# A change to a kernel

A Trainium2 kernel in raw Bass. Each change is traced through the code before it is run; then its result is given, and at the end why.

## The inputs

From the reference program:

~~~python
kernel_name = 'mk_conv_attn_hybrid_d2_conv_nchw256_r4_d4c63b'
~~~

The reference program's inputs, by name, type and shape:

~~~text
x: float32 [4, 64, 16, 16]
L0_conv_proj1_w: float32 [64, 64]
L0_conv_proj1_b: float32 [64]
L0_conv_conv0_w: float32 [64, 1, 5, 5]
L0_conv_conv0_b: float32 [64]
L0_conv_inproj_w: float32 [64, 64]
L0_conv_inproj_b: float32 [64]
L0_conv_dw_w: float32 [64, 1, 3, 3]
L0_conv_dw_b: float32 [64]
L0_conv_ln_g: float32 [64]
L0_conv_ln_b: float32 [64]
L0_conv_off_w: float32 [64, 144]
L0_conv_off_b: float32 [144]
L0_conv_mask_w: float32 [64, 72]
L0_conv_mask_b: float32 [72]
L0_conv_outproj_w: float32 [64, 64]
L0_conv_outproj_b: float32 [64]
L0_conv_conv_w: float32 [64, 64]
L0_conv_conv_b: float32 [64]
L0_conv_proj2_w: float32 [64, 64]
L0_conv_proj2_b: float32 [64]
L1_attn_att_w: float32 [192]
L1_attn_z_w: float32 [64, 128]
L1_attn_z_b: float32 [64]
L1_attn_r_w: float32 [64, 128]
L1_attn_r_b: float32 [64]
L1_attn_f_w: float32 [64, 128]
L1_attn_f_b: float32 [64]
L1_ffn_router_w: float32 [8, 64]
L1_ffn_w1: float32 [8, 64, 64]
L1_ffn_b1: float32 [8, 64]
L1_ffn_w2: float32 [8, 64, 64]
L1_ffn_b2: float32 [8, 64]
~~~

## The kernel

This version passes the check below. Parts that the changes do not touch are left out, as marked.

~~~python
import math
from contextlib import ExitStack
import concourse.bass as bass
from concourse import mybir
ALU = mybir.AluOpType
ACT = mybir.ActivationFunctionType
AX_X = mybir.AxisListType.X
F32 = mybir.dt.float32
BF16 = mybir.dt.bfloat16
I32 = mybir.dt.int32
P = 128
B, C, H, W = 4, 64, 16, 16
BL = 2
BH = B // BL
HW = H * W
N = BL * HW
IT = HW // P
G, GC, K3 = 8, 8, 3
NPT = K3 * K3
XL = 4
XQ = W // XL
XG = XL * G
VW = XL * C
OM = 3 * G * NPT
E = 8
EP = E // 2
# ... lines 27 to 33 left out
TILE = 32
TG = P // TILE
PE5, PE3 = 20, 9
AR = 3
# ... lines 38 to 42 left out
QB = 4
PARTS = 3
FIELDS = [
    ("proj1", P), ("w5", 25), ("w3", 9), ("b_proj1", 1), ("b_conv0", 1), ("b_dw", 1), ("g_ln", 1), ("b_ln", 1),
    ("eps", 1), ("one", 1), ("minus_one", 1), ("b_proj2", 1), ("b_outproj", 1), ("b_conv", 1), ("wb", 1), ("wc", 1),
    ("b_z", 1), ("b_r", 1), ("b_f", 1), ("b1", EP), ("later", 2), ("ident2", C),
    ("ident", P), ("wa", BH), ("center", P), ("mean", P),
    ("inproj", C), ("offmask", OM), ("b_row", C + OM),
    ("outproj_t", P), ("conv", P), ("proj2", P), ("proj2_t", P),
    ("zx", P), ("za", P), ("rx", P), ("ra", P), ("fx", P), ("fa", P),
    ("w1", EP * BH * P), ("w2", EP * C), ("router", BH * E), ("b2", C), ("pick", EP * P), ("rank", E),
    ("base", 2 * NPT * XL), ("grid", W),
]
COL = {}
_at = 0
for _name, _width in FIELDS:
    COL[_name] = (_at, _width)
    _at += _width
NCOL = _at
CUTS = [0, COL["ident"][0], COL["inproj"][0], COL["outproj_t"][0], COL["w1"][0], NCOL]
def conv_attn_moe(nc, A_x, A_w, v_dram, out):
    ctx = ExitStack()
    with ctx:
        def sb(name, shape, dt=F32):
            return ctx.enter_context(nc.sbuf_tensor(name, shape, dt))
        def sem(name):
            return ctx.enter_context(nc.semaphore(name))
        wts = sb("wts", [P, NCOL])
        def w(name, a=0, b=None, p0=0, p1=P):
            at, width = COL[name]
            return wts[p0:p1, at + a:at + (width if b is None else b)]
        def half(bh):
            return bh * 64, bh * 64 + 64
        x_in = sb("x_in", [P, BL, HW])
        ones = sb("ones", [PARTS, 3, P], BF16)
        idle = sb("idle", [P, 512], BF16)
        ident4 = sb("ident4", [P, TILE])
        center4 = sb("center4", [P, 2, C])
        cenh = sb("cenh", [P, P])
        w_oc = sb("w_oc", [P, P])
# ... lines 83 to 95 stand in the diff
        h_dense = sb("h_dense", [P, BL, VWX, H, XQ])
        b_dwc = sb("b_dwc", [P, 1])
        ln_room = sb("ln_room", [P, 4 * BL, HW])
        sq, lnv, rstd, xn = (ln_room[:, i * BL:(i + 1) * BL, :] for i in range(4))
        x1 = sb("x1", [P, BL, HW])
        v_tok = sb("v_tok", [P, BL, CELLS])
        v_win = sb("v_win", [P, BL, K5, CELLS])
        past = sb("past", [P, BL, 2 * NPT * XG])
        minus_ident = sb("minus_ident", [P, P])
        lmax = sb("lmax", [P, BL, XG])
        lsub = sb("lsub", [P, BL, NPT, XG])
        prob = sb("prob", [P, BL, NPT * XG])
        psum_p = sb("psum_p", [P, BL, XG])
        rsum = sb("rsum", [P, BL, XG])
        near_hat = sb("near_hat", [P, BL, NPT * XG])
        o_abs = sb("o_abs", [P, BL, 2 * NPT * XG])
        a5_rows_sb = sb("a5_rows_sb", [P, BL, len(POOLED), K5 * XG])
        over_sum = sb("over_sum", [P, BL])
        far = sb("far", [1, BL], I32)
        ym = sb("ym", [P, BL, K3, NPT * XG])
        terms = sb("terms", [P, BL, K3, K3, NPT * XG])
        diag_room = terms[:, :, :, :, :].rearrange("p b x y c -> p (b x y c)")
        diag5 = diag_room[:, 0:PE5 * TILE].rearrange("p (k n) -> p k n", k=PE5)
        diag3 = diag_room[:, PE5 * TILE:(PE5 + PE3) * TILE].rearrange("p (k n) -> p k n", k=PE3)
        prod = sb("prod", [P, BL, K5, K5, VW])
        tap_room = prod[:, :, :, :, :].rearrange("p b y x c -> p b (y x c)")
        by_tap5 = tap_room[:, :, 0:TG * HW].rearrange("p b (r n) -> p b r n", r=TG)
        by_tap3 = tap_room[:, :, TG * HW:2 * TG * HW].rearrange("p b (r n) -> p b r n", r=TG)
        samp = sb("samp", [P, BL, VW])
        samp_t = sb("samp_t", [P, BL, HW])
        by_slab = ln_room[:, :, :].rearrange("p (b r) n -> p b r n", b=BL)
        zu = sb("zu", [P, BL, HW])
        xb = sb("xb", [P, BL, HW])
        s_pos = sb("s_pos", [P, BL, 2, NPT * XG])
        s_hy = sb("s_hy", [P, NPT * XG])
        s_hx = sb("s_hx", [P, NPT * XG])
        s_min = sb("s_min", [P, NPT * XG])
# ... lines 133 to 163 left out
        rx_ = late(HW)
        fz_ = late(HW)
        gsum = late(HW)
        sq2 = late(HW)
        lnv2 = late(HW)
        rstd2 = late(HW)
        sq3 = late(HW)
        lnv3 = late(HW, place="terms")
        rstd3 = late(HW, place="terms")
        x2 = late(HW, place="terms")
        h_act = prod[:, :, :, :, :].rearrange("p b y x c -> p b (y x c)")[:, :, 0:EP * BH * HW].rearrange(
            "p b (e n) -> p b e n", e=EP)
        h_cmb = late(2, BH * HW)
        res = sb("res", [P, BL, HW])
        smax = sb("smax", [P, BL, IT, BH])
        a_col = sb("a_col", [P, BL, IT, BH])
        a_max = sb("a_max", [P, BL, IT, BH])
        nbias = sb("nbias", [P, BL, IT, BH])
        prsum = sb("prsum", [P, BL, IT, BH])
        prinv = sb("prinv", [P, BL, IT, BH])
        NT = IT * BH
        rmax = sb("rmax", [P, BL, NT])
        rsub = sb("rsub", [P, BL, NT, E])
        r1 = sb("r1", [P, BL, NT, E])
        k1 = sb("k1", [P, BL, NT])
        p1 = sb("p1", [P, BL, NT, E])
        rest = sb("rest", [P, BL, NT, E])
        m2 = sb("m2", [P, BL, NT])
        e2 = sb("e2", [P, BL, NT, E])
        r2 = sb("r2", [P, BL, NT, E])
        k2 = sb("k2", [P, BL, NT])
        p2 = sb("p2", [P, BL, NT, E])
        both = sb("both", [P, BL, NT, E])
        apart = sb("apart", [P, BL, NT, E])
        gap = sb("gap", [P, BL, NT])
        lead = sb("lead", [P, BL, NT])
        tilt = sb("tilt", [P, BL, NT, E])
# ... lines 201 to 208 stand in the diff
        x_loaded = sem("x_loaded")
        pads_zero = sem("pads_zero")
        zeros_set = sem("zeros_set")
        edges_cleared = sem("edges_cleared")
        ones_set = sem("ones_set")
        idle_set = sem("idle_set")
        diag5_set = sem("diag5_set")
        ident4_set = sem("ident4_set")
        center4_cleared = sem("center4_cleared")
        center4_set = sem("center4_set")
        diag3_set = sem("diag3_set")
        cenh_set = sem("cenh_set")
# ... lines 221 to 226 stand in the diff
        acc5_step = sem("acc5_step")
        taps5_done = sem("taps5_done")
        taps3_done = sem("taps3_done")
        out5_act = sem("out5_act")
        out5_dve = sem("out5_dve")
        out3_act = sem("out3_act")
        out3_dve = sem("out3_dve")
        xb_ready = sem("xb_ready")
        conv5_done = sem("conv5_done")
        h_ready = sem("h_ready")
        h_copied = sem("h_copied")
        halo_copied = sem("halo_copied")
        combos_done = sem("combos_done")
        combos_copied = sem("combos_copied")
        d1_done = sem("d1_done")
        v_done = sem("v_done")
        v_copied = sem("v_copied")
        sq1_done = sem("sq1_done")
        var1_done = sem("var1_done")
        ln1_done = sem("ln1_done")
        rstd1_done = sem("rstd1_done")
        xn_done = sem("xn_done")
        x1_done = sem("x1_done")
        off_done = sem("off_done")
        abs_y_done = sem("abs_y_done")
        mask_done = sem("mask_done")
        abs_done = sem("abs_done")
        near_x_done = sem("near_x_done")
        off_saved = [sem("off_x_saved"), sem("off_y_saved")]
        minus_ident_set = sem("minus_ident_set")
        near_term_done = sem("near_term_done")
        lmax_done = sem("lmax_done")
        lsub_done = sem("lsub_done")
        prob_done = sem("prob_done")
        psum_done = sem("psum_done")
        a5_copied = sem("a5_copied")
        pool_prod_done = sem("pool_prod_done")
# ... lines 264 to 327 left out
        combT_done = sem("combT_done")
        combT_copied = sem("combT_copied")
        hid_done = sem("hid_done")
        gelu_done = sem("gelu_done")
        spread_done = sem("spread_done")
        hcmb_done = sem("hcmb_done")
# ... lines 334 to 344 left out
        def edge_rows(bh, dy):
            p0, p1_ = half(bh)
            n = abs(dy - K5 // 2) * XQ
            return (p0, p0 + n) if dy < K5 // 2 else (p1_ - n, p1_)
        def inner_rows(bh, dy):
            p0, p1_ = half(bh)
            n = abs(dy - K5 // 2) * XQ
            return (p0 + n, p1_) if dy < K5 // 2 else (p0, p1_ - n)
        def window(bl, dy):
            row = v_tok[:, bl, 0:VW] if dy == K5 // 2 else v_win[:, bl, dy, 0:VW]
            return bass.AP(row.tensor, row.offset, [list(row.ap[0]), [C, K5], [GC, XG], [1, GC]])
        def tokens(tile, bl, bh, xl):
            p0, p1_ = half(bh)
            return tile[p0:p1_, bl, xl * 64:xl * 64 + 64]
        def row_group(r):
            return r * TILE, r * TILE + TILE
        def tap5_out(r, t):
            o0, o1 = row_group(t)
            return ps[o0:o1, r, :].rearrange("p (b y x) -> p b y x", b=BL, y=H)
        def tap3_out(bl, r, t):
            o0, o1 = row_group(t)
            return grid(ps[o0:o1, QB * (1 - bl) + r, 0:HW])
        def tap5_banks(bl, first, last):
            return ps[:, first:last, bl * HW:(bl + 1) * HW]
        def tap3_banks(bl, first, last):
            at = QB * (1 - bl)
            return ps[:, at + first:at + last, 0:HW]
        def h_ps(bl):
            return ps[:, (QB, 0)[bl], (HW, 0)[bl]:(HW, 0)[bl] + HW]
        def d1_ps(bl):
            return bank(1 - bl, 1)[:, 0:HW]
        def var1_ps(bl):
            return bank(1 - bl, 1)[:, HW:2 * HW]
        def hid_out(bl, ep, bh):
            at = ep % 2 * HW
            return bank(bl, bh)[:, at:at + HW]
        def hid_in(bl, ep):
            at = ep % 2 * HW
            return ps[:, bl * QB:bl * QB + BH, at:at + HW]
# ... lines 384 to 390 stand in the diff
        def slab_pair(bl, half_):
            first = SLAB_BANKS[2 * half_]
            return ps[:, first:first + 2, bl * VW:(bl + 1) * VW]
        def close_ps(bl):
            return bank(bl, 0)[:, 0:VW]
        def turned_ps(bl):
            return bank(bl, 0)[:, HW:2 * HW]
        def om_ps(bl, kind):
            return bank(bl, (3, 2, 1)[kind])[:, 0:NPT * XG]
        def off_ps(bl, axis):
            return om_ps(bl, axis)
        def msk_ps(bl):
            return om_ps(bl, 2)
        def points(ap):
            return ap.rearrange("p (q x g) -> p q x g", x=XL, g=G)
        def a5_rows(bl, first, last):
            i, at = (0, first) if first < AR else (1, first - AR)
            return bank(bl, i)[:, at * K5 * XG:(at + last - first) * K5 * XG].rearrange(
                "p (y x c) -> p y x c", x=K5, c=XG)
        block = ctx.enter_context(nc.Block())
        @block.sync
        def _(sp):
            sp.dma_start(x_in[:, :, :], A_x).then_inc(x_loaded, 16)
            for i in (1, 3):
                sp.dma_start(wts[:, CUTS[i]:CUTS[i + 1]], A_w[:, CUTS[i]:CUTS[i + 1]]).then_inc(w_loaded[i], 16)
            sp.wait_ge(zeros_set, 1)
            for dy in FETCHED:
                for bh in range(BH):
                    e0, e1 = edge_rows(bh, dy)
# ... lines 420 to 425 stand in the diff
                    for bh in range(BH):
                        d0, d1_ = inner_rows(bh, dy)
                        s0 = d0 + (dy - K5 // 2) * XQ
                        sp.dma_start(v_win[d0:d1_, bl, dy, :], v_tok[s0:s0 + d1_ - d0, bl, :]).then_inc(
                            (v_above if dy < K5 // 2 else v_below)[bl], 16)
            for bl in range(BL):
                for bh in range(BH):
                    p0, p1_ = half(bh)
                    inside = v_blocks[BL * bh + bl, :, 2:2 + H, :].rearrange("q y n -> y q n")
                    sp.dma_start(inside, v_tok[p0:p1_, bl, :]).then_inc(v_stored[bl], 16)
            for bl in range(BL):
                sp.wait_ge(v_stored[bl], 16 * BH)
            for bl in range(BL):
                sp.wait_ge(res_done, bl + 1)
                sp.dma_start(out[:, bl * HW:(bl + 1) * HW], res[:, bl, :]).then_inc(out_stored, 16)
            sp.wait_ge(out_stored, 16 * BL)
        @block.gpsimd
        def _(pool):
            g = nc.gpsimd
            g.memset(upad[:, :, :, :], 0.0).then_inc(pads_zero, 1)
            g.memset(ones[:, :, :], 1.0).then_inc(ones_set, 1)
            pool.wait_ge(ones_set, 1)
            g.memset(ones[:, 1, 0:P:XQ], 0.0).then_inc(ones_set, 1)
            g.memset(ones[:, 2, XQ - 1:P:XQ], 0.0).then_inc(ones_set, 1)
            g.memset(h_dense[:, :, :, :, :], 0.0).then_inc(ones_set, 1)
            g.memset(hpad[:, :, :, :], 0.0).then_inc(pads_zero, 1)
            g.memset(zeros[:, :], 0.0).then_inc(zeros_set, 1)
            g.memset(center4[:, :, :], -1.0 / C).then_inc(center4_cleared, 1)
            pool.wait_ge(w_loaded[0], 16)
            pool.wait_ge(w_loaded[1], 16)
            pool.wait_ge(ident4_set, 1)
            g.tensor_tensor(diag3[:, :, :], ident4[:, :].unsqueeze(1).broadcast_to([P, PE3, TILE]),
                            w("w3", 0, PE3).unsqueeze(2).broadcast_to([P, PE3, TILE]), ALU.mult).then_inc(diag3_set, 1)
            pool.wait_ge(center4_cleared, 1)
            blocks = center4[:, :, :].rearrange("p i c -> p (i c)")
            own = bass.AP(blocks.tensor, blocks.offset, [list(blocks.ap[0]), [C + TILE, 2], [1, TILE]])
            g.tensor_scalar(own, ident4[:, :].unsqueeze(1).broadcast_to([P, 2, TILE]), -1.0 / C, None,
                            ALU.add).then_inc(center4_set, 1)
            for i, name in enumerate(("b_r", "b_f")):
                g.tensor_scalar(half_rf[:, i:i + 1], w(name), 0.5, None, ALU.mult).then_inc(half_set, 1)
            g.tensor_scalar(minus_ident[:, :], w("ident"), -1.0, None, ALU.mult).then_inc(minus_ident_set, 1)
            g.tensor_scalar(cenh[:, :], w("center"), 0.5, None, ALU.mult).then_inc(cenh_set, 1)
            g.tensor_scalar(xb[:, :, :], x_in[:, :, :], w("b_proj2"), None, ALU.add).then_inc(xb_ready, 1)
            pool.wait_ge(w_loaded[2], 16)
            left = w("b_row", p1=PARTS)
            for i in range(PARTS - 1):
                if i:
                    pool.wait_ge(b_row_step, 3 * i)
                g.tensor_copy(b_row_part[:, i, :], left).then_inc(b_row_step, 1)
                pool.wait_ge(b_row_step, 3 * i + 1)
                g.tensor_scalar(b_row_rest[:, i, :], b_row_part[:, i, :], w("later", i, i + 1, 0, PARTS), None,
                                ALU.mult).then_inc(b_row_step, 1)
                pool.wait_ge(b_row_step, 3 * i + 2)
                g.tensor_tensor(b_row_rest[:, i, :], b_row_rest[:, i, :], left, ALU.add).then_inc(b_row_step, 1)
                left = b_row_rest[:, i, :]
# ... lines 481 to 488 stand in the diff
                    pool.wait_ge(b2_step, 2 * i)
                g.tensor_copy(b2_parts[:, i, :], left).then_inc(b2_step, 1)
                if i < PARTS - 1:
                    pool.wait_ge(b2_step, 2 * i + 1)
                    g.tensor_tensor(b2_rest[:, i, :], left, b2_parts[:, i, :], ALU.subtract).then_inc(b2_step, 1)
                    left = b2_rest[:, i, :]
            pool.wait_ge(ones_set, 4)
            for bl in range(BL):
                pool.wait_ge(h_ready, bl + 1)
                rows = hpad[:, bl, 1:1 + H, 1:1 + W].rearrange("p y (q x) -> p x y q", x=XL)
                g.tensor_copy(h_dense[:, bl, 0:2, :, 1:XQ], rows[:, 2:4, :, 0:XQ - 1]).then_inc(halo_copied, 1)
                g.tensor_copy(h_dense[:, bl, 2 + XL:VWX, :, 0:XQ - 1], rows[:, 0:2, :, 1:XQ]).then_inc(halo_copied, 1)
            def products(bl, dy):
                pool.wait_ge(v_below[bl], 16 * BH * len(POOLED))
                pool.wait_ge(a5_copied, bl + 1)
                win = window(bl, dy)
                weights = a5_rows_sb[:, bl, dy - AR, :].rearrange("p (d x) -> p d x", d=K5)
                g.tensor_tensor(prod[:, bl, dy, :, :].rearrange("p d (x c) -> p d x c", c=GC), win,
                                weights.unsqueeze(3).broadcast_to([P, K5, XG, GC]),
                                ALU.mult).then_inc(pool_prod_done, 1)
            def near_terms(bl):
                pool.wait_ge(ym_done, K3 * (bl + 1))
                pool.wait_ge(near_x_done, bl + 1)
                g.tensor_tensor(terms[:, bl, 1, :, :], ym[:, bl, :, :],
                                near_hat[:, bl, :].unsqueeze(1).broadcast_to([P, K3, NPT * XG]),
                                ALU.mult).then_inc(near_term_done, 1)
            near_terms(0)
            near_terms(1)
            for bl in range(BL):
                for dy in POOLED:
                    products(bl, dy)
            for bl in range(BL):
                pool.wait_ge(far_set, bl + 1)
                is_far = pool.value_load(far[0:1, bl:bl + 1], min_val=0, max_val=1)
                with pool.If(is_far > 0):
                    pool.wait_ge(samp_done, bl + 1)
                    pool.wait_ge(v_stored[bl], 16 * BH)
# ... lines 526 to 534 left out
                    def hats(dst, axis, coordinate):
                        at = wts[:, bass.ds(g0 + coordinate, 1)].broadcast_to([P, NPT * XG])
                        g.tensor_tensor(dst, s_pos[:, bl, axis, :], at, ALU.subtract)
# ... lines 538 to 546 left out
                    with pool.Fori(0, H) as y:
                        for bh in range(BH):
                            p0, p1_ = half(bh)
                            row = v_blocks[BL * bh + bl].rearrange("q r n -> r q n")[bass.ds(y + 2, 1), :,
                                                                                     2 * C:2 * C + VW]
                            pool.dma_start(s_v[p0:p1_, :].rearrange("p (q n) -> p q n", q=XQ),
# ... lines 553 to 579 left out
            for bl in range(BL):
                pool.wait_ge(x2_done, bl + 1)
                pool.wait_ge(t2_done, bl + 1)
                pool.wait_ge(combT_copied, BL)
                g.tensor_tensor(base_out[:, bl, :], t2[:, bl, :], x2[:, bl, :], ALU.add).then_inc(base_done, 1)
        @block.scalar
        def _(act):
# ... lines 587 to 608 left out
            a.activation(router_c[:, :], bank(1, 3)[:, HW + P:HW + P + BH * E], ACT.Copy)
# ... lines 610 to 675 left out
            def softmax_exp(bl):
                act.wait_ge(nbias_done, bl + 1)
                for bh in range(BH):
                    for it in range(IT):
                        a.activation(pr[:, bl, bh * IT + it, :], bank(bl, bh)[:, it * HW:(it + 1) * HW], ACT.Exp,
                                     bias=nbias[:, bl, it, bh:bh + 1],
                                     accum_out=prsum[:, bl, it, bh:bh + 1]).then_inc(exp_done, 1)
# ... lines 683 to 734 left out
            for n in range(EP * BL):
                ep, bl = expert(n)
                act.wait_ge(hid_done, n // 2 + 1)
                a.activation(h_act[:, bl, ep, :].rearrange("p (b n) -> p b n", b=BH), hid_in(bl, ep), ACT.Gelu,
                             bias=w("b1", ep, ep + 1)).then_inc(gelu_done, 1)
        @block.vector
        def _(dve):
# ... lines 742 to 744 left out
            v.tensor_tensor(ident4[:, :], w("ident2", 0, TILE), w("ident2", TILE, C), ALU.add).then_inc(ident4_set, 1)
            dve.wait_ge(ident4_set, 1)
            v.tensor_tensor(diag5[:, :, :], ident4[:, :].unsqueeze(1).broadcast_to([P, PE5, TILE]),
                            w("w5", 0, PE5).unsqueeze(2).broadcast_to([P, PE5, TILE]), ALU.mult).then_inc(diag5_set, 1)
            def taps(bl, first, side, acc, padded, weights, bias, step):
                for n, k in enumerate(range(first, side * side)):
# ... lines 751 to 754 left out
                    else:
                        dve.wait_ge(step, bl * (side * side - first) + n)
# ... lines 757 to 877 left out
            def inverse_rows(bl):
                for bh in range(BH):
# ... lines 880 to 882 left out
                    for it in range(IT):
                        v.tensor_scalar(pr[:, bl, bh * IT + it, :], pr[:, bl, bh * IT + it, :],
                                        prinv[:, bl, it, bh:bh + 1], None, ALU.mult).then_inc(norm_done, 1)
# ... lines 886 to 952 left out
            def over_e(t, bl):
                return t[:, bl, :].unsqueeze(2).broadcast_to([P, NT, E])
            def logits(bl):
                return bank(bl, 2)[:, 0:NT * E].rearrange("p (t e) -> p t e", e=E)
            def rstd_tok(bl):
                return bank(bl, 2)[:, NT * E:NT * E + NT]
            steps = [0]
            rank = w("rank").unsqueeze(1).broadcast_to([P, NT, E])
            routed(lambda b: v.tensor_reduce(rmax[:, b, :], logits(b), AX_X, ALU.max), route_done)
            for bl in range(BL):
                dve.wait_ge(route_step[bl], 1)
                v.tensor_tensor(rsub[:, bl, :, :], logits(bl), over_e(rmax, bl), ALU.subtract).then_inc(rsub_done, 1)
            routed(lambda b: v.scalar_tensor_tensor(out=r1[:, b, :, :], in0=rsub[:, b, :, :], scalar=0.0, in1=rank,
                                                    op0=ALU.is_equal, op1=ALU.mult), rsub_done)
            routed(lambda b: v.tensor_reduce(k1[:, b, :], r1[:, b, :, :], AX_X, ALU.max))
            routed(lambda b: v.tensor_tensor(p1[:, b, :, :], rank, over_e(k1, b), ALU.is_equal))
            routed(lambda b: v.scalar_tensor_tensor(out=rest[:, b, :, :], in0=p1[:, b, :, :], scalar=-1e30,
                                                    in1=rsub[:, b, :, :], op0=ALU.mult, op1=ALU.add))
            routed(lambda b: v.tensor_reduce(m2[:, b, :], rest[:, b, :, :], AX_X, ALU.max))
            routed(lambda b: v.tensor_tensor(e2[:, b, :, :], rest[:, b, :, :], over_e(m2, b), ALU.is_equal))
            routed(lambda b: v.tensor_tensor(r2[:, b, :, :], e2[:, b, :, :], rank, ALU.mult))
            routed(lambda b: v.tensor_reduce(k2[:, b, :], r2[:, b, :, :], AX_X, ALU.max))
            routed(lambda b: v.tensor_tensor(p2[:, b, :, :], rank, over_e(k2, b), ALU.is_equal))
            routed(lambda b: v.tensor_tensor(both[:, b, :, :], p1[:, b, :, :], p2[:, b, :, :], ALU.add))
            routed(lambda b: v.tensor_tensor(apart[:, b, :, :], p1[:, b, :, :], p2[:, b, :, :], ALU.subtract))
            for bl in range(BL):
                normed3(bl)
                dve.wait_ge(rstd_turned, bl + 1)
                v.tensor_tensor(gap[:, bl, :], m2[:, bl, :], rstd_tok(bl), ALU.mult).then_inc(gap_done, 1)
            routed(lambda b: v.scalar_tensor_tensor(out=tilt[:, b, :, :], in0=apart[:, b, :, :], scalar=0.5,
                                                    in1=over_e(lead, b), op0=ALU.mult, op1=ALU.mult), lead_done)
            routed(lambda b: v.scalar_tensor_tensor(out=comb[:, b, :, :], in0=both[:, b, :, :], scalar=0.5,
                                                    in1=tilt[:, b, :, :], op0=ALU.mult, op1=ALU.add))
            routed(lambda b: v.tensor_copy(cparts[:, b, :, 0, :], comb[:, b, :, :]))
            routed(lambda b: v.tensor_tensor(crest[:, b, :, :], comb[:, b, :, :], cparts[:, b, :, 0, :],
                                             ALU.subtract))
            routed(lambda b: v.tensor_copy(cparts[:, b, :, 1, :], crest[:, b, :, :]))
            for bl in range(BL):
                dve.wait_ge(route_step[bl], steps[0])
                v.tensor_tensor(cparts[:, bl, :, 2, :], crest[:, bl, :, :], cparts[:, bl, :, 1, :],
                                ALU.subtract).then_inc(comb_done, 1)
# ... lines 994 to 1000 stand in the diff
                dve.wait_ge(spread_done, n + 1)
                if n >= 4:
                    dve.wait_ge(y_done, n - 3)
                v.tensor_tensor(h_cmb[:, bl, ep % 2, :], h_act[:, bl, ep, :], spread_bank(n),
                                ALU.mult).then_inc(hcmb_done, 1)
            for bl in range(BL):
                dve.wait_ge(base_done, bl + 1)
                dve.wait_ge(y_done, 2 * EP - 2 + 2 * bl)
                v.tensor_tensor(res[:, bl, :], bank(bl, 3)[:, 0:HW], base_out[:, bl, :], ALU.add).then_inc(res_done, 1)
        @block.tensor
        def _(pe):
            def mm(out_, lhsT, rhs, start=True, stop=True):
                return nc.tensor.matmul(out_, lhsT, rhs, start=start, stop=stop, skip_group_check=True)
            def keep_warm(n, into):
                for _ in range(n):
                    mm(into, idle[:, 0:P], idle[:, :])
            pe.wait_ge(idle_set, 1)
            keep_warm(WARM["projection"], bank(1, 3))
            pe.wait_ge(x_loaded, 16)
            pe.wait_ge(w_loaded[0], 16)
            for bl in range(BL):
                mm(bank(bl, 0)[:, 0:HW], w("proj1"), x_in[:, bl, :]).then_inc(proj1_done, 1)
            keep_warm(WARM["conv5"], bank(1, 3))
            def conv5():
                for step in range(PE5 // TG):
                    for r in range(TG):
                        p0, p1_ = row_group(r)
                        for t in range(TG):
                            k = step * TG + t
                            last = mm(tap5_out(r, t), diag5[p0:p1_, k, :],
                                      upad[p0:p1_, :, k // K5:k // K5 + H, k % K5:k % K5 + W],
                                      step == 0, step == PE5 // TG - 1)
                last.then_inc(taps5_done, 1)
            def sum_taps5(bl):
                pe.wait_ge(out5_act, bl + 1)
                pe.wait_ge(out5_dve, bl + 1)
                for r in range(TG):
                    o0, o1 = row_group(r)
                    last = mm(h_ps(bl)[o0:o1, :], ident4[:, :], by_tap5[:, bl, r, :])
                last.then_inc(conv5_done, 1)
            def conv3(bl):
                pe.wait_ge(h_ready, bl + 1)
                for first in range(0, PE3, TG):
                    for r in range(TG):
                        p0, p1_ = row_group(r)
                        for k in range(first, min(first + TG, PE3)):
                            last = mm(tap3_out(bl, r, k % TG), diag3[p0:p1_, k, :],
                                      hpad[p0:p1_, bl, k // K3:k // K3 + H, k % K3:k % K3 + W],
                                      k < TG, k >= PE3 - TG)
                last.then_inc(taps3_done, 1)
            def sum_taps3(bl):
# ... lines 1052 to 1054 left out
                for part in range(2):
                    for bh in range(BH):
                        o0, o1 = half(bh)
                        last = mm(d1_ps(bl)[o0:o1, :].rearrange("p (x n) -> p n x", x=XL), center4[:, part, :],
# ... lines 1059 to 1061 left out
            def combos():
# ... lines 1063 to 1068 left out
                mm(bank(1, 3)[:, HW + P:HW + P + BH * E], w("center"), w("router"))
# ... lines 1070 to 1073 left out
            def values(bl):
                pe.wait_ge(h_copied, bl + 1)
                pe.wait_ge(halo_copied, 2 * bl + 2)
                for part, (e0, e1) in enumerate(((2, 2 + XL), (0, 2), (2 + XL, VWX))):
                    mm(bank(bl, 0)[:, e0 * C:e1 * C].rearrange("p (x c) -> p x c", c=C), ones[:, part, :],
                       b_row[:, 0:C].unsqueeze(1).broadcast_to([PARTS, e1 - e0, C]), part == 0, False)
                for e in range(VWX):
                    for bh in range(BH):
                        p0, p1_ = half(bh)
                        last = mm(bank(bl, 0)[p0:p1_, e * C:(e + 1) * C],
                                  h_dense[p0:p1_, bl, e, :, :].rearrange("p y q -> p (y q)"),
                                  w("inproj", p0=p0, p1=p1_), False, True)
                last.then_inc(v_done, 1)
            def bias_rows(bl, kinds):
                for kind in kinds:
                    rows = b_row[:, C + kind * NPT * G:C + (kind + 1) * NPT * G].rearrange("p (q g) -> p q g", g=G)
                    mm(om_ps(bl, kind).rearrange("p (q x g) -> p q x g", x=XL, g=G), ones[:, 0, :],
                       rows.unsqueeze(2).broadcast_to([PARTS, NPT, XL, G]), True, False)
            def offsets(bl):
                pe.wait_ge(x1_done, bl + 1)
                for kind in (2, 1, 0):
                    for xl in range(XL):
                        for bh in range(BH):
                            p0, p1_ = half(bh)
                            into = om_ps(bl, kind).rearrange("p (q x g) -> p q x g", x=XL, g=G)[p0:p1_, :, xl, :]
                            last = mm(into, tokens(x1, bl, bh, xl),
                                      w("offmask", kind * NPT * G, (kind + 1) * NPT * G, p0, p1_), False, True)
# ... lines 1101 to 1117 left out
            pe.wait_ge(b_row_step, 3 * PARTS - 2)
# ... lines 1119 to 1155 left out
            def slab_tiles(at):
                dy = ROWS[at]
# ... lines 1158 to 1161 left out
                for dx in range(K5):
                    n = at * K5 + dx
                    o0, o1 = row_group(n % TG)
                    for r in range(TG):
                        p0, p1_ = row_group(r)
                        last = mm(slab_out(r)[o0:o1, :, :], ident4[p0:p1_, :], prod[p0:p1_, :, dy, dx, :],
                                  n < TG, n >= K5 * K5 - TG)
                if at == K5 - 1:
                    last.then_inc(slabs_done, 1)
            def window_sum():
# ... lines 1172 to 1174 left out
                for at in range(K5):
                    slab_tiles(at)
            def sum_slabs(bl):
# ... lines 1178 to 1180 left out
                for r in range(TG):
                    o0, o1 = row_group(r)
                    last = mm(close_ps(bl)[o0:o1, :], ident4[:, :], by_slab[:, bl, r, :])
# ... lines 1184 to 1188 left out
            def to_channels(bl):
                pe.wait_ge(samp_done, bl + 1)
                pe.wait_ge(slow_done, bl + 1)
                for xl in range(XL):
                    for bh in range(BH):
                        p0, p1_ = half(bh)
                        last = mm(turned_ps(bl)[p0:p1_, xl * 64:xl * 64 + 64], samp[p0:p1_, bl, xl * C:(xl + 1) * C],
                                  w("ident2", p0=p0, p1=p1_))
# ... lines 1197 to 1207 left out
            def scores(bl, it):
                if it == 0:
                    pe.wait_ge(q_done, bl + 1)
                    pe.wait_ge(t0_copied, bl + 1)
                for m in range(2):
                    for bh in range(BH):
                        p0, p1_ = half(bh)
                        o0, o1 = half(m)
                        c0 = it * P + m * 64
                        last = mm(bank(bl, bh)[o0:o1, it * HW:(it + 1) * HW], q[p0:p1_, bl, c0:c0 + 64],
                                  xh[p0:p1_, bl, :])
                if it == IT - 1:
                    last.then_inc(scores_done, 1)
            def token_major(bl):
                pe.wait_ge(xh_done, bl + 1)
                at = COL["ident"][0]
                for it in range(IT):
                    last = mm(bank(bl, 2)[:, it * HW:it * HW + P + BH], xh[:, bl, it * P:(it + 1) * P],
                              wts[:, at:at + P + BH])
                last.then_inc(xtok_done, 1)
            def turn(bl):
                for bh in range(BH):
                    pe.wait_ge(norm_done, BH * IT * bl + IT * (bh + 1))
                    for it in range(IT):
                        for jt in range(IT):
                            c0 = jt * HW + it * P
                            last = nc.tensor.transpose(bank(bl, bh)[:, c0:c0 + P],
                                                       pr[:, bl, bh * IT + it, jt * P:(jt + 1) * P], w("ident"))
                    last.then_inc(pT_done, 1)
            def attend(bl):
                pe.wait_ge(pT_copied_act, bl + 1)
                pe.wait_ge(pT_copied_dve, bl + 1)
                for jt in range(IT):
                    for bh in range(BH):
                        p0, p1_ = half(bh)
                        last = mm(bank(bl, 2)[p0:p1_, HW:2 * HW], xh_tok[:, bl, jt, p0:p1_],
# ... lines 1244 to 1280 left out
            variance(1, sq2, sq2_done, var2_done)
            scores(0, 0)
            scores(0, 1)
            token_major(0)
            scores(1, 0)
            scores(1, 1)
            token_major(1)
            for bl in range(BL):
                gates_x(bl)
            for bl in range(BL):
                turn(bl)
            for bl in range(BL):
                attend(bl)
            for bl in range(BL):
                gates(bl)
            def route(bl):
                pe.wait_ge(t2_done, bl + 1)
                for it in range(IT):
                    last = mm(bank(bl, 2)[:, it * BH * E:(it + 1) * BH * E], t2[:, bl, it * P:(it + 1) * P],
                              router_c[:, :])
                last.then_inc(route_done, 1)
            def turn_rstd(bl):
                pe.wait_ge(rstd3_done, bl + 1)
                pe.wait_ge(rsub_done, bl + 1)
                for it in range(IT):
                    at = NT * E + it * BH
                    last = mm(bank(bl, 2)[:, at:at + BH], rstd3[:, bl, it * P:(it + 1) * P], w("ident")[:, 0:P:C])
                last.then_inc(rstd_turned, 1)
            def hidden(pair, bl):
                if pair == 0:
                    pe.wait_ge(x2_done, bl + 1)
                else:
                    pe.wait_ge(gelu_done, 2 * bl + 2)
                for ep in (2 * pair, 2 * pair + 1):
                    for bh in range(BH):
                        p0, p1_ = half(bh)
                        at = (ep * BH + bh) * P
                        last = mm(hid_out(bl, ep, bh), w("w1", at, at + P, p0, p1_), x2[p0:p1_, bl, :])
# ... lines 1319 to 1349 stand in the diff
                for bh in range(BH):
                    p0, p1_ = half(bh)
                    last = mm(bank(bl, 3)[p0:p1_, 0:HW], w("w2", ep * C, (ep + 1) * C),
                              h_cmb[:, bl, ep % 2, bh * HW:(bh + 1) * HW], False, ep == EP - 1)
                last.then_inc(y_done, 1)
            for bl in range(BL):
                centre3(bl)
                route(bl)
            for bl in range(BL):
                variance(bl, sq3, sq3_done, var3_done)
            keep_warm(WARM["route"], bank(0, 3))
            for bl in range(BL):
                turn_rstd(bl)
            hidden(0, 0)
            hidden(0, 1)
# ... lines 1365 to 1385 stand in the diff
    import numpy as np
    def both(a):
        return np.concatenate([a, a], 0)
    def diag(a):
        out = np.zeros((P, P), np.float32)
        out[:C, :C] = a
        out[C:, C:] = a
        return out
    def sides(a):
        out = np.zeros((2, C, 2, a.shape[1]), np.float32)
        out[0, :, 0] = a
        out[1, :, 1] = a
        return out.reshape(P, -1)
    def top(a):
        out = np.zeros((P, a.shape[1]), np.float32)
        out[:a.shape[0]] = a
        return out
    g = {k: np.asarray(a) for k, a in i.items()}
    L0, L1, FF = "L0_conv_", "L1_attn_", "L1_ffn_"
    f = {}
    f["proj1"] = diag(g[L0 + "proj1_w"])
    f["w5"] = both(g[L0 + "conv0_w"].reshape(C, 25))
    f["w3"] = both(g[L0 + "dw_w"].reshape(C, 9))
    for name, key in (("b_proj1", "proj1_b"), ("b_conv0", "conv0_b"), ("b_dw", "dw_b"), ("g_ln", "ln_g"),
                      ("b_ln", "ln_b"), ("b_proj2", "proj2_b"), ("b_outproj", "outproj_b"), ("b_conv", "conv_b")):
        f[name] = both(g[L0 + key][:, None])
    f["eps"] = np.full((P, 1), 1e-5, np.float32)
    f["one"] = np.ones((P, 1), np.float32)
    f["minus_one"] = -np.ones((P, 1), np.float32)
    for n, name in ((1, "wb"), (2, "wc")):
        f[name] = both(g[L1 + "att_w"][n * C:(n + 1) * C, None])
    f["wa"] = sides(g[L1 + "att_w"][:C, None])
    for gate in "zrf":
        f["b_" + gate] = both(g[L1 + gate + "_b"][:, None])
        f[gate + "x"] = diag(g[L1 + gate + "_w"][:, :C].T)
        f[gate + "a"] = diag(g[L1 + gate + "_w"][:, C:].T)
    rows = np.arange(P)[:, None]
    f["later"] = -(rows > np.arange(2)).astype(np.float32)
    f["b1"] = g[FF + "b1"].reshape(EP, P).T
# ... lines 1425 to 1435 left out
    f["b_row"] = top(np.tile(b_row, (PARTS, 1)))
# ... lines 1437 to 1440 left out
    w1 = np.zeros((BH, C, EP, BH, 2, C), np.float32)
    for bh in range(BH):
        w1[bh, :, :, bh] = g[FF + "w1"].reshape(EP, 2, C, C).transpose(2, 0, 1, 3)
    f["w1"] = w1.reshape(P, -1)
    f["w2"] = g[FF + "w2"].reshape(EP, P, C).transpose(1, 0, 2).reshape(P, EP * C)
    f["router"] = sides(g[FF + "router_w"].T)
    f["b2"] = top(np.tile(g[FF + "b2"], (PARTS, 1)))
    pick = np.zeros((P, EP, 2, C), np.float32)
    for e in range(E):
        pick[e:PARTS * E:E, e // 2, e % 2] = 1.0
    f["pick"] = pick.reshape(P, EP * P)
# ... lines 1452 to 1455 left out
    f["rank"] = np.tile(E - np.arange(E, dtype=np.float32), (P, 1))
# ... lines 1457 to 1479 left out
~~~

## The check

Each version is built for the chip and then run in the instruction-level simulator with its race detector on. The run must end, and the outputs must be finite and agree with the reference within bounds. A version can fail by a data race, a semaphore race, a deadlock, NaN or inf, wrong values, a read of memory that it has not written, or a refusal by the build. The simulator fills memory that was never written with NaN and refuses most reads of bytes that still belong to an earlier tile. The race detector takes semaphore waits and drains, with what follows from them, as order. Queue order serves between TensorE's matmuls and transposes, except in the row-tile case below; on another engine it does not order a compute instruction's write after an earlier compute instruction's read, whatever the distance. It also counts as data races, when nothing orders them, two engines on one PSUM bank and 32-partition quadrant, reads included; two matmuls from different row tiles of one tiling mode into one bank and quadrant; and two Pool instructions in which different Q7 cores both read or both write the same 16 partitions, the cores being counted from each operand's start partition. A wait on an engine's compute instruction covers its earlier compute instructions. Most reads of SBUF or PSUM bytes last written under another tensor's name are refused, padding included.

## Change 1, to the kernel above

~~~diff
--- before.py
+++ after.py
@@ -83,13 +83,14 @@
         b_oc = sb("b_oc", [P, 1])
         w2c = sb("w2c", [P, P])
         half_rf = sb("half_rf", [P, 2])
-        pick_b = sb("pick_b", [PARTS * E, EP * P], BF16)
+        pick_b = sb("pick_b", [2 * TILE, EP * P], BF16)
         ident_b = sb("ident_b", [P, P], BF16)
         b_row = sb("b_row", [PARTS, C + OM], BF16)
         b_row_rest = sb("b_row_rest", [PARTS, 2, C + OM])
         b_row_part = sb("b_row_part", [PARTS, 2, C + OM], BF16)
         b2_parts = sb("b2_parts", [PARTS * E, PARTS, C], BF16)
         b2_rest = sb("b2_rest", [PARTS * E, 2, C])
+        b2_stack = sb("b2_stack", [PARTS * TILE, C], BF16)
         upad = sb("upad", [P, BL, UP, UP])
         acc5 = sb("acc5", [P, BL, HW])
         hpad = sb("hpad", [P, BL, HP, HP])
@@ -201,8 +202,8 @@
         router_c = sb("router_c", [P, BH * E])
         comb = sb("comb", [P, BL, NT, E])
         crest = sb("crest", [P, BL, NT, E])
-        cparts = sb("cparts", [P, BL, NT, PARTS, E], BF16)
-        comb_t = sb("comb_t", [PARTS * E, BL, BH * HW], BF16)
+        cparts = sb("cparts", [P, BL, NT, TILE // E, E], BF16)
+        comb_t = sb("comb_t", [PARTS * TILE, BL, BH * HW], BF16)
         ps = ctx.enter_context(nc.psum_tensor("ps", [P, BL * QB, 512], F32))
         def bank(bl, i):
             return ps[:, bl * QB + i, :]
@@ -221,6 +222,8 @@
         half_set = sem("half_set")
         pick_set = sem("pick_set")
         b2_step = sem("b2_step")
+        pads_cleared = sem("pads_cleared")
+        experts_copied = sem("experts_copied")
         b_row_step = sem("b_row_step")
         proj1_done = sem("proj1_done")
         u_ready = sem("u_ready")
@@ -384,7 +387,7 @@
         def expert(n):
             return n // 4 * 2 + n % 2, n // 2 % BL
         def spread_bank(n):
-            return bank(n % 2, 2) if n // 2 != 2 else bank(0, n % 2)
+            return bank(n % 2, 2) if n // 2 % 2 == 0 else bank(0, n % 2)
         SLAB_BANKS = (2, 3, 6, 7)
         def slab_out(r):
             return ps[:, SLAB_BANKS[r], :].rearrange("p (b n) -> p b n", b=BL)
@@ -420,6 +423,12 @@
                     sp.dma_start(v_win[e0:e1, :, dy, :], zeros[0:e1 - e0, :].rearrange("p (b n) -> p b n", b=BL)
                                  ).then_inc(edges_cleared, 16)
             sp.wait_ge(edges_cleared, len(FETCHED) * BH * 16)
+            sp.wait_ge(pick_set, 1)
+            sp.dma_start(pick_b[TILE:TILE + PARTS * E, :], pick_b[0:PARTS * E, :]).then_inc(experts_copied, 16)
+            sp.wait_ge(pads_cleared, 1)
+            sp.wait_ge(b2_step, 2 * PARTS - 1)
+            for i in range(PARTS):
+                sp.dma_start(b2_stack[i * TILE:i * TILE + PARTS * E, :], b2_parts[:, i, :]).then_inc(experts_copied, 16)
             for bl in range(BL):
                 sp.wait_ge(v_copied, bl + 1)
                 for dy in FETCHED:
@@ -481,8 +490,10 @@
             pool.wait_ge(b_row_step, 3 * PARTS - 3)
             g.tensor_copy(b_row[:, :], left).then_inc(b_row_step, 1)
             pool.wait_ge(w_loaded[4], 16)
-            g.tensor_copy(pick_b[:, :], w("pick", p1=PARTS * E)).then_inc(pick_set, 1)
+            g.tensor_copy(pick_b[0:PARTS * E, :], w("pick", p1=PARTS * E)).then_inc(pick_set, 1)
             g.tensor_copy(ident_b[:, :], w("ident")).then_inc(pick_set, 1)
+            g.memset(b2_stack[:, :], 0.0).then_inc(pads_cleared, 1)
+            g.memset(cparts[:, :, :, PARTS, :], 0.0).then_inc(pads_cleared, 1)
             left = w("b2", p1=PARTS * E)
             for i in range(PARTS):
                 if i:
@@ -994,7 +1005,7 @@
             for bl in range(BL):
                 dve.wait_ge(combT_done, bl + 1)
                 v.tensor_copy(comb_t[:, bl, :],
-                              bank(bl, 2).bitcast(BF16)[0:PARTS * E, 0:BH * HW]).then_inc(combT_copied, 1)
+                              bank(bl, 2).bitcast(BF16)[0:PARTS * TILE, 0:BH * HW]).then_inc(combT_copied, 1)
             for n in range(EP * BL):
                 ep, bl = expert(n)
                 dve.wait_ge(gelu_done, n + 1)
@@ -1319,31 +1330,36 @@
                 last.then_inc(hid_done, 1)
             def turn_comb(bl):
                 pe.wait_ge(pick_set, 2)
+                pe.wait_ge(pads_cleared, 2)
                 pe.wait_ge(comb_done, bl + 1)
                 turned = bank(bl, 2).bitcast(BF16)
                 for bh in range(BH):
                     for it in range(IT):
                         c0 = bh * HW + it * P
-                        last = nc.tensor.transpose(
-                            turned[0:PARTS * E, c0:c0 + P],
-                            cparts[:, bl, it * BH + bh, :, :].rearrange("p a e -> p (a e)"), ident_b[:, :])
+                        for r in range(PARTS):
+                            o0, o1 = row_group(r)
+                            last = nc.tensor.transpose(
+                                turned[o0:o1, c0:c0 + P],
+                                cparts[:, bl, it * BH + bh, :, :].rearrange("p a e -> p (a e)"), ident_b[:, :])
                 last.then_inc(combT_done, 1)
             def bias2(bl):
-                pe.wait_ge(b2_step, 2 * PARTS - 1)
-                for i in range(PARTS):
-                    for bh in range(BH):
-                        p0, p1_ = half(bh)
-                        mm(bank(bl, 3)[p0:p1_, 0:HW], b2_parts[:, i, :], comb_t[:, bl, bh * HW:(bh + 1) * HW],
-                           i == 0, False)
-            def spread(n):
-                ep, bl = expert(n)
-                if n < 2:
-                    pe.wait_ge(combT_copied, n + 1)
-                elif n // 2 == 2:
+                pe.wait_ge(experts_copied, 16 * (PARTS + 1))
+                pe.wait_ge(combT_copied, bl + 1)
+                for bh in range(BH):
+                    p0, p1_ = half(bh)
+                    mm(bank(bl, 3)[p0:p1_, 0:HW], b2_stack[:, :], comb_t[:, bl, bh * HW:(bh + 1) * HW], True, False)
+            def spread_pair(first):
+                if first == 2:
                     pe.wait_ge(gelu_done, 6)
-                else:
-                    pe.wait_ge(hcmb_done, (n - 1, n - 3)[n // 6])
-                mm(spread_bank(n), pick_b[:, ep * P:(ep + 1) * P], comb_t[:, bl, :]).then_inc(spread_done, 1)
+                elif first > 2:
+                    pe.wait_ge(hcmb_done, first - 2)
+                for n in (first, first + 1):
+                    if first == 0:
+                        pe.wait_ge(combT_copied, n + 1)
+                    ep, bl = expert(n)
+                    at = n % 2 * TILE
+                    mm(spread_bank(n), pick_b[at:at + PARTS * E, ep * P:(ep + 1) * P],
+                       comb_t[at:at + PARTS * E, bl, :]).then_inc(spread_done, 1)
             def second(n):
                 ep, bl = expert(n)
                 pe.wait_ge(hcmb_done, n + 1)
@@ -1365,21 +1381,17 @@
             for bl in range(BL):
                 turn_comb(bl)
             hidden(1, 0)
-            spread(0)
-            spread(1)
+            spread_pair(0)
+            for bl in range(BL):
+                bias2(bl)
             hidden(1, 1)
-            for bl in range(BL):
-                bias2(bl)
-            spread(2)
+            spread_pair(2)
             second(0)
-            spread(3)
             second(1)
-            spread(4)
-            spread(5)
+            spread_pair(4)
             second(2)
             second(3)
-            spread(6)
-            spread(7)
+            spread_pair(6)
             for n in range(4, 2 * EP):
                 second(n)
 def _packed(i):
~~~

### Trace

1. The diff, hunk by hunk.
 - `pick_b` grows from 24 to 64 rows, and `b2_stack` [96, C] bf16 is new.
 - `cparts` gets 4 part slots instead of 3; `comb_t` grows from 24 to 96 rows.
 - New semaphores: `pads_cleared` and `experts_copied`.
 - `spread_bank` now alternates: n=0,1 and 4,5 use bank(0,2)/bank(1,2); n=2,3 and 6,7 use bank(0,0)/bank(0,1).
 - SP: one DMA copies `pick_b` rows 0..23 to rows 32..55, and three DMAs fill `b2_stack` from `b2_parts`, all on `experts_copied`.
 - Pool: the `pick_b` copy is limited to rows 0..23; there are two new memsets.
 - DVE: the `comb_t` copy takes 96 partitions.
 - PE: three transposes per block into three quadrants; `bias2` becomes one K=96 product per half; `spread_pair` replaces `spread`; the call order changes.

2. Transposes. `cparts[:, bl, it*BH+bh, :, :]` is [128, 32], so each output is 32 partitions by 128, at partitions 0, 32 and 64. The largest c0 is 256+128 = 384, ending at bf16 column 512, which is 1 KiB of the 2 KiB bank. Each takes all 128 input rows, so the three differ in column tile only, with disjoint quadrants. Unit-step even runs that start on a 4-byte boundary, as here, keep every two-byte element at its own address. The input columns are parts 0..2 from DVE and part 3 from the Pool memset. The lines `pe.wait_ge(pads_cleared, 2)` and `pe.wait_ge(comb_done, bl + 1)` cover both writers. Legal and ordered.

3. Values. Each block of 32 rows of `comb_t` holds 24 part rows and 8 zero rows. `b2_stack` rows 32i..32i+23 hold `b2_parts[:, i]`, with the rest zero from the memset. A K=96 product therefore sums the same three terms the old loop did. The row-32 copy of `pick_b` against rows 32..55 of `comb_t` gives the same spread as rows 0..23. The arithmetic is unchanged.

4. Could SP hang in its new place? It waits for `pick_set` 1, `pads_cleared` 1 and `b2_step` 5. Pool reaches these before its h, v and a5 waits, after loads and `ident4_set`. In the printed Pool lines nothing before them waits on `edges_cleared`, v_win or later SP work. SP issues weight cuts 1 and 3 before this point; cut 4's load stands elsewhere. No cycle shows.

5. Are the sources of these DMAs ready? `pick_set` 1 comes with the `pick_b` copy, the first of that semaphore's two increments. `pads_cleared` 1 comes with the `b2_stack` memset. `b2_step` counts 1,2 / 3,4 / 5: copy, subtract, copy, subtract, copy, so 5 is the last copy. The DMA writes to `b2_stack` follow its memset. Each source and the memset are closed by these waits.

6. `experts_copied` totals 16·4 = 64, and `bias2` waits for `16 * (PARTS + 1)` = 64. That full count means all four DMAs landed, so reads of `b2_stack` after it are ordered. `comb_t` for each half is covered by `combT_copied` bl+1.

7. PE order at the first spreads: `turn_comb(0)`, `turn_comb(1)`, `hidden(1, 0)`, `spread_pair(0)`, then `bias2` for both bl. In `spread_pair(0)`:
 - n=0: wait `combT_copied` 1, at = 0, reads `pick_b[0:24]` and `comb_t[0:24, 0]`. The Pool write of `pick_b` is covered by `pick_set` 2 in `turn_comb`.
 - n=1: wait `combT_copied` 2, at = 32, reads `pick_b[32:56, 128:256]`. The writer is the SP DMA `pick_b[TILE:TILE + PARTS * E, :]`.
 Question: what orders that DMA before the n=1 matmul?

8. The waits ahead of it. `pick_set` and `pads_cleared` are Pool increments that come before the DMA or do not concern it. `combT_copied` is DVE, following `combT_done` and `comb_done`. `hidden(1, 0)` waits for `gelu_done` 2 from ACT. None is raised by this DMA. The only wait on `experts_copied` is in `bias2`, which stands after `spread_pair(0)` in the same stream. The semaphore is new in this diff, so lines outside it cannot wait on it.

9. Could an indirect order exist? SP goes on to issue the v_win DMAs, and Pool waits on `v_below` before its products, whose results lead eventually to the router. That shows the pick DMA was issued earlier, not that it landed. SP itself never waits for `experts_copied`. The Trainium skill's DMA page says completion is not FIFO per issuing engine and that the full increment of a DMA's own semaphore is what shows its data landed. The later DMAs on the queue therefore give no order. The write of rows 32..55 and the read by n=1 are unordered: a finding, on every schedule.

10. In time the copy should land well before the route stage, so stale or NaN data is unlikely in the simulator. The race stays because only semaphore order counts.

11. Remaining spreads, banks. Pair 2 writes bank(0,0)/(0,1) after `gelu_done` 6; gelu n=4,5 are ep 2,3 of bl 0, the last readers there. Pair 4 reuses bank(0,2)/(1,2) after `hcmb_done` 2, the readers n=0,1. Pair 6 waits `hcmb_done` 4, the readers n=2,3. In a pair the row tiles 0 and 32 write different banks, so no row-tile collision arises.

12. `spread_done` with two row tiles: DVE waits n+1 in order. The TensorE page states that matmuls finish in program order across tiles, so n=1 cannot raise the count first on the chip. How the detector orders increments across row tiles is less sure, but this is a weaker suspicion than step 9.

13. Progress: DVE n=4 needs `spread_done` 5 and `y_done` 1; PE runs second(0), second(1) and pair 4 with `hcmb_done` at most 2 first. n=6 needs pair 6 (`hcmb_done` 4) and `y_done` 3, raised by second(2). No deadlock.

14. Weighing: shapes, values, banks and progress hold. The one certain fault is the n=1 matmul reading `pick_b[32:56]` with no wait on the copying DMA, the `experts_copied` wait coming only afterwards in `bias2`. The forecast is a data race on SBUF between the SP DMA and TensorE.

Verdict before the run: it fails with a data race (chance of passing: 5 in 100).

### Result

The version passed the check. It also gave the right result on a Trainium2 chip.

## Why change 1 passed

A near version failed with a data race:

~~~text
PsumBankConflict: PSUM bank conflict (core 0): PE WRITE(ps) and the earlier DVE READ(ps) both use PSUM bank 6, partitions 0-31, and nothing orders them: the earlier instruction is DVE instruction #139 and engine PE is only synchronized with DVE instructions through #138.
Prior Instruction I-881 : DVE TensorCopy wait:S[combT_done]>=2 out=[dt.bfloat16@comb_t_set+512:[[1024, 96], [1, 512]]] in=[dt.bfloat16@ps_set+6144:[[8192, 96], [1, 512]]]  update:S[combT_copied]++1
[cut]
~~~

From that version to this one:

~~~diff
--- before.py
+++ after.py
@@ -1350,12 +1350,11 @@
                     mm(bank(bl, 3)[p0:p1_, 0:HW], b2_stack[:, :], comb_t[:, bl, bh * HW:(bh + 1) * HW], True, False)
             def spread_pair(first):
-                if first == 0:
-                    pe.wait_ge(combT_copied, 1)
-                elif first == 2:
-                    pe.wait_ge(combT_copied, 2)
+                if first == 2:
                     pe.wait_ge(gelu_done, 6)
-                else:
+                elif first > 2:
                     pe.wait_ge(hcmb_done, first - 2)
                 for n in (first, first + 1):
+                    if first == 0:
+                        pe.wait_ge(combT_copied, n + 1)
                     ep, bl = expert(n)
                     at = n % 2 * TILE
~~~

The easiest break is in `spread_pair(0)`. `expert(1)` gives ep 1, bl 0, so the n=1 matmul reads `comb_t` of bl 0 but writes `spread_bank(1)` = `bank(1, 2)`, bank 6. DVE copies `comb_t` of bl 1 out of that bank. `pe.wait_ge(combT_copied, n + 1)` inside the loop makes n=1 wait for 2, which frees the bank. The near version waited for 1 only. Its message names the DVE copy with `combT_done`>=2 and bank 6, with PE synchronised only through DVE #138, likely the first copy; the PE writer is cut, likely n=1. The bank rule comes from the message and the PSUM page.

The other risk is `pick_b[32:56]`, read by n=1 before any `experts_copied` wait. It is likely ordered indirectly. SP issues that DMA before the `v_win` ones; Pool waits for the full `v_below`, and PE reads Pool's `prod` before routing (the wait is left out). By the DMA page 24 rows use the lowest 12 engines, the 60- or 56-row `v_win` copies the lowest 15 or 14, and each semaphore write lands after earlier writes of its engine. No run isolates this.

The trace in hindsight. Step 9 went wrong: "The later DMAs on the queue therefore give no order." It had found the chain through `v_below`, then applied "not FIFO" without counting engines. The DMA page's counterexample is a later k=1 copy after an earlier k=16 one. Here `pick_b[TILE:TILE + PARTS * E, :]` has 24 rows, k=12, and `inner_rows` gives 60 or 56 rows, k=15 or 14, so the later full counts include all 12 earlier engines. Steps 10 and 14 repeat the error.

Step 7 quoted the wait for 2 at n=1, but step 11 began its bank check at pair 2, so the DVE read of bank 6 was never named as what that wait protects. Step 12's doubt about increments of `spread_done` did not materialise.

To carry over. When a DMA's own semaphore is awaited only after a reader, follow later same-queue HWDGE copies that the reader does depend on, and compare which engines each uses before calling a race. When waits are merged for paired matmuls, check each output bank's last reader as well as the operands.
